# A change to a kernel

A Trainium2 kernel in raw Bass. Each change is traced through the code before it is run; then its result is given, and at the end why.

## The inputs

From the reference program:

~~~python
kernel_name = 'mk_cond_seq_d1_seqx_r4_7206e9'
~~~

The reference program's inputs, by name, type and shape:

~~~text
x: float32 [16, 256, 256]
cond_1024: float32 [16, 256]
L0_cond_W_ada: float32 [256, 256]
L0_cond_b_ada: float32 [256]
L0_cond_ln1_g: float32 [256]
L0_cond_ln1_b: float32 [256]
L0_cond_Wqkv: float32 [3072, 256]
L0_cond_qn_g: float32 [64]
L0_cond_qn_b: float32 [64]
L0_cond_kn_g: float32 [64]
L0_cond_kn_b: float32 [64]
L0_cond_Wout: float32 [256, 1024]
L0_cond_mlp_g: float32 [256]
L0_cond_mlp_b: float32 [256]
L0_cond_Wgate: float32 [8, 256]
L0_cond_fc1s: float32 [8, 1024, 256]
L0_cond_b1s: float32 [8, 1024]
L0_cond_fc2s: float32 [8, 256, 1024]
L0_cond_b2s: float32 [8, 256]
~~~

## The kernel

This version passes the check below. Parts that the changes do not touch are left out, as marked.

~~~python
import numpy as np
import concourse.bass as bass
from concourse import mybir
from contextlib import ExitStack
F32 = mybir.dt.float32
F32R = mybir.dt.float32r
BF16 = mybir.dt.bfloat16
I32 = mybir.dt.int32
U32 = mybir.dt.uint32
ALU = mybir.AluOpType
ACT = mybir.ActivationFunctionType
AX = mybir.AxisListType
P = 128
B, N, D = 16, 256, 256
H, HD = 16, 64
E, DD = 8, 1024
# ... lines 17 to 19 left out
TT = N // P
DC = D // P
HC = DD // P
UNITS = H // 2
GU = UNITS // 2
GW = GU * 2 * HD
TILES = TOK // P
KT = CAP // P
# ... lines 28 to 33 left out
FIRST_LOOPED, LAST_LOOPED = 2, B - 3
CHUNKS = {(7, 0): ("q", 0), (7, 1): ("k", 0), (0, 0): ("q", 1), (0, 1): ("k", 1), (1, 0): ("v", 0), (1, 1): ("v", 1),
          (3, 0): ("q", 0), (3, 1): ("k", 0), (4, 0): ("q", 1), (4, 1): ("k", 1), (5, 0): ("v", 0), (5, 1): ("v", 1)}
ODD_STEPS = (0, 1, 7)
def group_of(b, hp):
    return b * 2 + (3 if hp == 7 else 1 if hp in ODD_STEPS else 2)
def batch_slots(b):
# ... lines 41 to 47 stand in the diff
def make_counts():
    table, slots = {}, []
    totals = {}
    def hit(kind, b, key):
        totals[kind] = totals.get(kind, 0) + 1
        table[kind, b, key] = totals[kind]
    for b in range(-1, B + 1):
        cur, nxt, prv = 0 <= b < B, b + 1 < B, 1 <= b <= B
        for hp, pos, name, who in batch_slots(b):
# ... lines 57 to 63 stand in the diff
            if live:
                hit("newton", b, hp)
# ... lines 66 to 77 stand in the diff
    if isinstance(b, int):
        return COUNTS[kind, b, key]
    first, second = COUNTS[kind, FIRST_LOOPED, key], COUNTS[kind, FIRST_LOOPED + 1, key]
    step = second - first
    assert COUNTS[kind, LAST_LOOPED, key] == first + step * (LAST_LOOPED - FIRST_LOOPED)
    return b * step + (first - step * FIRST_LOOPED)
def bank_free(b, key):
# ... lines 85 to 87 left out
    who, count = COUNTS["free", bi, key]
# ... lines 89 to 94 left out
def slot_bank(b, key):
    return COUNTS["bank", b if isinstance(b, int) else FIRST_LOOPED, key]
def has_second(b):
    return not isinstance(b, int) or b + 2 < B
# ... lines 99 to 106 left out
class Need:
    def __init__(self, eng):
        self.eng = eng
    def __call__(self, sem, count):
        if isinstance(count, int) and count <= 0:
            return
        self.eng.wait_ge(sem, count)
def over_batches(eng, batch):
    batch(-1, cur=False, nxt=True, prv=False)
    batch(0, cur=True, nxt=True, prv=False)
    batch(1, cur=True, nxt=True, prv=True)
    with eng.Fori(FIRST_LOOPED, LAST_LOOPED + 1) as b:
        batch(b, cur=True, nxt=True, prv=True)
    batch(B - 2, cur=True, nxt=True, prv=True)
    batch(B - 1, cur=True, nxt=False, prv=True)
    batch(B, cur=False, nxt=False, prv=True)
def build(nc, x, condT, w_adaT, vecs, w_qk, w_vT, w_outT, w_gateT, experts, b2s, consts, out):
    ctx = ExitStack()
    with ctx:
# ... lines 126 to 130 left out
        def sem(name):
            return ctx.enter_context(nc.semaphore(name))
        rows_dram = nc.dram_tensor("rows_dram", [TOK, ROW], F32, kind="Internal").ap()
        NV = vecs.shape[1]
        NCON = consts.shape[1]
        vec = sb("vec", [P, NV])
        con = sb("con", [P, NCON])
        LN1_G, LN1_B, B_ADA, MLP_G, MLP_B, GQ, BQ, GK, BK = 0, 2, 4, 6, 8, 10, 11, 12, 13
# ... lines 139 to 148 left out
        logit = sb("logit", [P, TILES, E])
        NH = 4 * GU * 2
        tok = sb("tok", [P, TT, D])
# ... lines 152 to 167 left out
        bias1 = sb("bias1", [P, DC, B])
# ... lines 169 to 171 left out
        wo_hi = sb("wo_hi", [P, UNITS, D], F32R)
        wo_lo = sb("wo_lo", [P, UNITS, D], F32R)
        wg_sb = sb("wg_sb", [P, DC, E])
        x_sb = sb("x_sb", [P, TT, D])
        xr_sb = sb("xr_sb", [P, TT, D])
        xh = sb("xh", [P, TT, D])
        hT = sb("hT", [P, DC, N])
        hT_hi = sb("hT_hi", [P, DC, N], F32R)
        hT_lo = sb("hT_lo", [P, DC, N], F32R)
# ... lines 181 to 183 left out
        qn = [sb(f"qn{i}", [P, 4, GW]) for i in range(2)]
        ssum = sb("ssum", [P, NH])
        V = [sb(f"V{i}", [P, TT, GW]) for i in range(2)]
        qkT = [sb(f"qkT{i}", [P, 2 * N]) for i in range(2)]
# ... lines 188 to 195 left out
        o_hi = sb("o_hi", [P, UNITS, N], F32R)
        o_lo = sb("o_lo", [P, UNITS, N], F32R)
        tokT = sb("tokT", [P, DC, N])
# ... lines 199 to 226 left out
        index = sb("index", [P, E * KT], I32)
# ... lines 228 to 256 left out
        pq = ps("pq", [P, 512])
        ch = [ps(f"ch{i}", [P, 512]) for i in range(2)]
# ... lines 259 to 268 left out
        x_in = sem("x_in")
        xr_in = sem("xr_in")
        tok_out = sem("tok_out")
# ... lines 272 to 276 left out
        bias1_ready = sem("bias1_ready")
# ... lines 278 to 283 left out
        qk_transposed = sem("qk_transposed")
        qk_evacuated = sem("qk_evacuated")
# ... lines 286 to 293 left out
        q_evacuated = sem("q_evacuated")
# ... lines 295 to 297 left out
        o_split = sem("o_split")
        wo_ready = sem("wo_ready")
        slot_filled = sem("slot_filled")
        act_read = sem("act_read")
        dve_read = sem("dve_read")
        chunk_summed = sem("chunk_summed")
        var_ready = sem("var_ready")
        log_var_done = sem("log_var_done")
        guess_ready = sem("guess_ready")
        rstd_ready = sem("rstd_ready")
# ... lines 308 to 313 stand in the diff
        pool_step = sem("pool_step")
        free_sem = {"act": act_read, "dve": dve_read}
        class Chain:
            def __init__(self, eng, semaphore, base=0):
                self.eng, self.sem, self.base, self.n = eng, semaphore, base, 0
# ... lines 319 to 324 left out
            def __call__(self, ins):
                self.n += 1
                ins.then_inc(self.sem, 1)
                self.eng.wait_ge(self.sem, self.count())
# ... lines 329 to 381 left out
        def three_passes(psum, l_hi, l_lo, r_hi, r_lo, first, last):
            nc.tensor.matmul(psum, l_lo, r_hi, start=first, stop=False)
            nc.tensor.matmul(psum, l_hi, r_lo, start=False, stop=False)
            return nc.tensor.matmul(psum, l_hi, r_hi, start=False, stop=last)
# ... lines 386 to 394 left out
        def w_lo_wait(eng, layer, e):
            if isinstance(e, int) and e == 0:
                eng.wait_ge((first_w1_lo_ready, first_w2_lo_ready)[layer - 1], 1)
            else:
                eng.wait_ge((w1_lo_ready, w2_lo_ready)[layer - 1], e)
# ... lines 400 to 407 left out
        def store_rows(sp, b):
# ... lines 409 to 411 left out
            sp.dma_start(r[:, 0:D].rearrange("(t p) d -> p t d", p=P), xh2[:, :, :]).then_inc(row_out, 16)
# ... lines 413 to 464 left out
        def phase23_scalar(act, power_guess):
# ... lines 466 to 473 left out
            def tokens(e):
                act.wait_ge(g_transposed, e)
                act.wait_ge(gT_lo_ready, e)
                for dst in (gT_hi, gT):
                    for c in range(DC):
                        ins = nc.scalar.activation(dst[:, c, :], mx[:, c * CAP:(c + 1) * CAP], ACT.Identity,
                                                   bias=vec[:, MLP_B + c:MLP_B + c + 1], scale=vec[:, MLP_G + c:MLP_G + c + 1])
# ... lines 481 to 484 left out
            nc.scalar.activation(gT[:, 0, :], ch[0][:, :], ACT.Identity,
                                 bias=vec[:, MLP_B:MLP_B + 1], scale=vec[:, MLP_G:MLP_G + 1]).then_inc(first_full, 1)
# ... lines 487 to 489 left out
            def expert(e, pair, par):
                for hc in range(HC):
# ... lines 492 to 495 left out
                    nc.scalar.activation(yT[:, hc % 2, :], ch[hc % 2][:, :], ACT.Gelu_apprx_tanh, bias=b1).then_inc(gelu_done, 1)
# ... lines 497 to 501 left out
        def phase23_tensor(pe):
# ... lines 503 to 540 left out
            def expert(e, pair, par):
# ... lines 542 to 554 left out
                if not is_last(e):
                    pe.wait_ge(gathered[1 - par], (next_pair(pair, par) + 1 - par) * (16 * KT))
# ... lines 557 to 562 left out
                for k in range(KT):
                    if not (isinstance(e, int) and e == 0):
                        pe.wait_ge(fc2_read, (e - 1) * KT + k + 1)
                    for hc in range(HC):
# ... lines 567 to 569 left out
                        ins = three_passes(fc2_bank[k], yT_hi[:, hc, rows], yT_lo[:, hc, rows], w2_hi[par][:, hc, :], w2_lo[par][:, hc, :],
                                           hc == 0, hc == HC - 1)
                    ins.then_inc(fc2_done, 1)
            over_experts(pe, expert)
# ... lines 574 to 580 stand in the diff
            dve.wait_ge(exp_done, 1)
            chain(V_.tensor_reduce(top[:, :], gates[:, :, :], AX.X, ALU.add))
            chain(V_.reciprocal(top[:, :], top[:, :]))
            V_.tensor_tensor(gates[:, :, :], gates[:, :, :], top3, ALU.mult).then_inc(gates_ready, 1)
# ... lines 585 to 634 left out
            V_.tensor_tensor(rank[:, :, :], rank_a[:, :, :], above[:, :, :], ALU.add).then_inc(rank_ready, 1)
# ... lines 636 to 652 left out
            V_.tensor_tensor(flat(w1_lo), w1, flat(w1_hi).bitcast(F32), ALU.subtract).then_inc(first_w1_lo_ready, 1)
            dve.wait_ge(w2_hi_ready, 1)
            V_.tensor_tensor(flat(w2_lo[0]), w2, flat(w2_hi[0]).bitcast(F32), ALU.subtract).then_inc(first_w2_lo_ready, 1)
# ... lines 656 to 667 left out
            V_.tensor_copy(index[:, :], pq[:, 0:E * KT]).then_inc(index_ready, 1)
            dve.wait_ge(b2_in, 16)
            def low_part(lo, full, hi, ready):
                V_.tensor_tensor(lo, full, hi.bitcast(F32), ALU.subtract).then_inc(ready, 1)
            dve.wait_ge(first_transposed, 1)
            V_.tensor_scalar(gT[:, 1, :], ch[1][:, :], vec[:, MLP_G + 1:MLP_G + 2], vec[:, MLP_B + 1:MLP_B + 2],
                             ALU.mult, ALU.add).then_inc(first_other_full, 1)
# ... lines 675 to 679 left out
            V_.tensor_tensor(gT_lo[:, 0, :], gT[:, 0, :], gT_hi[:, 0, :].bitcast(F32), ALU.subtract).then_inc(gT_lo_ready, 1)
            def expert(e, pair, par):
# ... lines 682 to 699 left out
                for k in range(KT):
# ... lines 701 to 703 left out
                    b2 = b2_sb[:, e, :] if isinstance(e, int) else flat(b2_sb)[:, bass.ds(e * D, D)]
                    w = row_w[:, par, k:k + 1]
                    V_.tensor_tensor(ysum[:, k % 2, :], fc2_bank[k], b2, ALU.add).then_inc(fc2_read, 1)
# ... lines 707 to 715 stand in the diff
            def batch(b, cur, nxt, prv):
                if has_second(b):
                    need(xh_ready, b + 2)
# ... lines 719 to 725 stand in the diff
                if cur:
                    src = (x[bass.ds(b, 1)].rearrange("o (t p) d -> p (o t) d", p=P)
                           if not isinstance(b, int) else x[b].rearrange("(t p) d -> p t d", p=P))
                    sp.dma_start(xr_sb[:, :, :], src).then_inc(xr_in, 16)
# ... lines 730 to 733 left out
        def _(sp):
            sp.dma_start(x_sb[:, :, :], x[0].rearrange("(t p) d -> p t d", p=P)).then_inc(x_in, 16)
# ... lines 736 to 739 left out
            sp.dma_start(vec[:, :], vecs).then_inc(cond_in, 16)
# ... lines 741 to 750 left out
        def _(pool):
            need = Need(pool)
            def refine(b, hp, extra=0):
                count = through("newton", b, hp) + extra
                n = NH + 4
                dst, v, y, a = rstd[1 if hp == 0 else 0][:, 0:n], var[:, 0:n], guess[:, 0:n], na[:, 0:n]
                need(guess_ready, count)
                nc.gpsimd.tensor_tensor(a, y, y, ALU.mult).then_inc(pool_step, 1)
                need(pool_step, count * 3 - 2)
                nc.gpsimd.tensor_tensor(a, a, v, ALU.mult).then_inc(pool_step, 1)
                need(pool_step, count * 3 - 1)
# ... lines 762 to 767 stand in the diff
            nc.gpsimd.memset(three_halves[:, :], 1.5).then_inc(ones_ready, 1)
            need(ones_ready, 1)
            need(centring_parts, 4)
            pool.wait_ge(con_in, 16)
            nc.gpsimd.tensor_tensor(centring[:, :], centring[:, :], ident, ALU.add).then_inc(centring_ready, 1)
            refine(-1, 0)
            for c in range(DC):
# ... lines 775 to 780 stand in the diff
                    par = (hp + 1) % 2
                    if (cur and hp > 0) or (hp == 0 and prv):
                        need(inverse_ready, u)
# ... lines 784 to 797 stand in the diff
        def _(act):
            need = Need(act)
            def power_guess(b, hp, extra=0):
                count = through("newton", b, hp) + extra
                n = NH + 4
                need(var_ready, count)
                need(rstd_ready, count - 1)
                nc.scalar.activation(log_var[:, 0:n], var[:, 0:n], ACT.Ln, scale=2.0).then_inc(log_var_done, 1)
                need(log_var_done, count)
                nc.scalar.activation(guess[:, 0:n], log_var[:, 0:n], ACT.Exp, scale=-0.5).then_inc(guess_ready, 1)
# ... lines 808 to 810 left out
            nc.scalar.activation(sig[:, :, :], condT_sb[:, :, :], ACT.Exp, scale=-1.0).then_inc(cond_exp_done, 1)
            def weights_high(g, a):
                for c in range(DC):
                    act.wait_ge(w_centred, (2 * g + a) * DC + c + 1)
                    nc.scalar.activation(split_qk(w_hi, g, a, c), centred_qk(a, c), ACT.Copy).then_inc(wqk_hi_ready, 1)
            def value_weights_high():
                act.wait_ge(wv_in, DC * 16)
                for c in range(DC):
                    nc.scalar.activation(w_hi[:, c, 2 * H * HD:], raw_v(c), ACT.Copy).then_inc(wv_hi_ready, 1)
            def chunk(b, hp, pos):
                key = (hp, pos)
                bank = ch[slot_bank(b, key)]
                name, t = CHUNKS[key]
                g = group_of(b, hp)
# ... lines 825 to 838 stand in the diff
                    ahead = (cur and nxt) or (cur and hp < UNITS - 1) or (nxt and hp == UNITS - 1)
                    live = (hp, 0) in CHUNKS and (cur if hp < 2 else nxt)
# ... lines 841 to 864 stand in the diff
                        nc.scalar.activation(tokT[:, :, :].rearrange("p c n -> p (c n)"),
                                             ch[slot_bank(b, (6, 0))][:, :], ACT.Copy).then_inc(act_read, 1)
# ... lines 867 to 878 stand in the diff
                        need(inverse_ready, u - 1)
                        for g in range(2 * TT):
# ... lines 881 to 898 stand in the diff
        def _(dve):
            need = Need(dve)
# ... lines 901 to 903 left out
            for r in range(2):
                for c in range(2):
                    nc.vector.memset(centring[r * HD:(r + 1) * HD, c * HD:(c + 1) * HD], -1.0 / HD if r == c else 0.0).then_inc(centring_parts, 1)
            def silu_of_condition():
# ... lines 908 to 910 left out
                nc.vector.tensor_tensor(silu[:, :, :], sig[:, :, :], condT_sb[:, :, :], ALU.mult).then_inc(silu_ready, 1)
# ... lines 912 to 914 left out
                nc.vector.tensor_scalar(q_vec[:, :], vec[:, GQ:GQ + 2], -HD ** -0.5, None, ALU.mult).then_inc(q_vec_ready, 1)
            def shift():
# ... lines 917 to 920 left out
                ins.then_inc(bias1_ready, 1)
            def low_parts(g, a):
                for c in range(DC):
                    dve.wait_ge(wqk_hi_ready, (2 * g + a) * DC + c + 1)
                    nc.vector.tensor_tensor(split_qk(w_lo, g, a, c), centred_qk(a, c), split_qk(w_hi, g, a, c).bitcast(F32),
                                            ALU.subtract).then_inc(wqk_lo_ready, 1)
            def split_wout(pair):
                dve.wait_ge(wsmall_in, 32)
                nc.vector.tensor_copy(wo_hi[:, pair, :], wo_sb[:, pair, :]).then_inc(wo_ready, 1)
                dve.wait_ge(wo_ready, 2 * pair + 1)
                nc.vector.tensor_tensor(wo_lo[:, pair, :], wo_sb[:, pair, :], wo_hi[:, pair, :].bitcast(F32), ALU.subtract).then_inc(wo_ready, 1)
            def row_stats(rows, at):
                for t in range(TT):
                    ins = nc.vector.bn_stats(bn[:, at + t, :], rows[:, t, :])
                ins.then_inc(dve_step, 1)
                chain.n += 1
                dve.wait_ge(dve_step, chain.count())
                nc.vector.memset(held_v[:, :], 0.0)
                for t in range(TT):
                    ins = nc.vector.bn_aggr(mv[:, at + t, :], bn[:, at + t, :])
                chain(ins)
            def token_rows(b):
                need(rstd_ready, through("newton", b, 4))
                need(row_out, (b - 1) * 16)
                for t in range(TT):
                    ins = nc.vector.tensor_scalar(xh2[:, t, :], tok[:, t, :], mv[:, 2 + t, 0:1],
                                                  rstd[0][:, NH + 2 + t:NH + 3 + t], ALU.subtract, ALU.mult)
                ins.then_inc(xh2_ready, 1)
            def normalise(b, hp):
# ... lines 950 to 958 stand in the diff
                                                  factors[:, NH + t:NH + t + 1], ALU.subtract, ALU.mult)
                ins.then_inc(xh_ready, 1)
            def last_stats():
                row_stats(tok, 2)
                nc.vector.tensor_scalar(var[:, NH + 2:NH + 4], mv[:, 2:4, 1], 0.5, 0.5 * EPS, ALU.mult, ALU.add).then_inc(var_ready, 1)
            def last_rows():
# ... lines 965 to 969 left out
                ins.then_inc(xh2_ready, 1)
            def head_sums(b, hp, pos):
                name, t = CHUNKS[hp, pos]
                c = 2 * t + pos
                need(act_read, through("act", b, (hp, pos)))
                nc.vector.tensor_reduce(ssum[:, c * 8:(c + 1) * 8],
                                        sq[c % 2][:, :].rearrange("p (h d) -> p h d", d=HD), AX.X, ALU.add).then_inc(chunk_summed, 1)
            need(x_in, 16)
            row_stats(x_sb, 0)
# ... lines 979 to 997 stand in the diff
                        need(attended, u - 2)
                        nc.vector.tensor_copy(probT[:, :], mx[:, :]).then_inc(probT_ready, 1)
                    if (cur and hp > 0) or (hp == 0 and prv):
# ... lines 1001 to 1012 stand in the diff
                            nc.vector.tensor_scalar(var[:, NH:NH + 4], mv[:, :, 1], 0.5, 0.5 * EPS, ALU.mult, ALU.add)
                        if cur if hp == 1 else nxt:
# ... lines 1015 to 1051 stand in the diff
                            need(slot_filled, through("slot", b, (1, 2)))
# ... lines 1053 to 1069 stand in the diff
            def counted(b, cur, nxt, prv):
                before = chain.n
                if not isinstance(b, int):
# ... lines 1073 to 1080 left out
        def _(pe):
# ... lines 1082 to 1100 left out
            def take_bank(b, key):
                free = bank_free(b, key)
                if free:
                    need(free_sem[free[0]], free[1])
                return ch[slot_bank(b, key)]
            def chunk(b, hp, pos):
                bank = take_bank(b, (hp, pos))
                name, t = CHUNKS[hp, pos]
                if pos == 0:
                    need(hT_split, b + 1 if hp < 2 else b + 2)
                if isinstance(b, int) and b < 0 and pos == 0:
                    if hp == 3:
                        need(wqk_lo_ready, 2)
                    if hp == 5:
                        need(wv_lo_ready, DC)
                    if hp == 7:
                        need(wqk_lo_ready, 6)
                if isinstance(b, int) and b < 0 and pos == 1 and hp in (3, 7):
                    need(wqk_lo_ready, 4 if hp == 3 else 8)
                col = "qkv".index(name) * H * HD + (GW if hp in ODD_STEPS else 0)
                for c in range(DC):
                    ins = three_passes(bank[:, :], hT_hi[:, c, t * P:(t + 1) * P], hT_lo[:, c, t * P:(t + 1) * P],
                                       w_hi[:, c, col:col + GW], w_lo[:, c, col:col + GW], c == 0, c == DC - 1)
                ins.then_inc(slot_filled, 1)
            def scores(u, par):
                need(lo_ready, u + 1)
                need(prob_ready, u)
                for it in range(TT):
                    for q_part, k_part in ((qk_lo, qk_hi), (qk_hi, qk_lo), (qk_hi, qk_hi)):
                        for hh in range(2):
                            rows = slice(hh * HD, (hh + 1) * HD)
                            at = (hh * TT + it) * N
# ... lines 1133 to 1138 stand in the diff
                        ins = nc.tensor.transpose(bank[:, c * N + t * P:c * N + (t + 1) * P], rows[:, t, c * P:(c + 1) * P], ident)
                ins.then_inc(slot_filled, 1)
            def batch(b, cur, nxt, prv):
                for hp in range(UNITS):
# ... lines 1143 to 1147 left out
                        centre_weights(1, 0)
                        centre_weights(1, 1)
                    live = (hp, 0) in CHUNKS and (cur if hp < 2 else nxt)
# ... lines 1151 to 1156 stand in the diff
                        ins.then_inc(qk_transposed, 1)
                    behind = (cur and hp > 1) or (hp < 2 and prv)
                    if behind:
# ... lines 1160 to 1162 left out
                        for hh in range(2):
                            for jt in range(TT):
                                for it in range(TT):
                                    at = (hh * TT + it) * N + jt * P
                                    to = (hh * TT + jt) * N + it * P
                                    ins = nc.tensor.transpose(mx[:, to:to + P], pr[:, at:at + P], ident)
                        ins.then_inc(prob_transposed, 1)
                    if live:
# ... lines 1171 to 1180 stand in the diff
                        i = (hp - 2) % GU
                        gpar = ((hp - 2) // GU) % 2
                        if i == 0:
                            need(act_read, through("act", b, (1, 1)) if hp == 6 else through("act", b, (0, 0)) - 1)
                        for jt in range(TT):
                            for hh in range(2):
                                at = (hh * TT + jt) * N
# ... lines 1188 to 1194 stand in the diff
                    if hp == 1 and nxt:
# ... lines 1196 to 1221 stand in the diff
    import concourse.bacc as bacc
    from concourse.bass_utils import run_bass_kernel_spmd
    a = {k.removeprefix("L0_cond_"): np.asarray(v) for k, v in inputs.items()}
# ... lines 1225 to 1259 left out
~~~

## The check

Each version is built for the chip and then run in the instruction-level simulator with its race detector on. The run must end, and the outputs must be finite and agree with the reference within bounds. A version can fail by a data race, a semaphore race, a deadlock, NaN or inf, wrong values, a read of memory that it has not written, or a refusal by the build. The simulator fills memory that was never written with NaN and refuses most reads of bytes that still belong to an earlier tile. The race detector takes semaphore waits and drains, with what follows from them, as order. Queue order serves between TensorE's matmuls and transposes, except in the row-tile case below; on another engine it does not order a compute instruction's write after an earlier compute instruction's read, whatever the distance. It also counts as data races, when nothing orders them, two engines on one PSUM bank and 32-partition quadrant, reads included; two matmuls from different row tiles of one tiling mode into one bank and quadrant; and two Pool instructions in which different Q7 cores both read or both write the same 16 partitions, the cores being counted from each operand's start partition. A wait on an engine's compute instruction covers its earlier compute instructions. Most reads of SBUF or PSUM bytes last written under another tensor's name are refused, padding included.

## Change 1, to the kernel above

~~~diff
--- before.py
+++ after.py
@@ -41,7 +41,9 @@
     cur, nxt, prv = 0 <= b < B, b + 1 < B, 1 <= b <= B
     out = [(hp, pos, name, "act") for (hp, pos), (name, _) in CHUNKS.items() if (cur if hp < 2 else nxt)]
     if prv:
-        out += [(1, 3, "wout", "dve"), (6, 0, "tokT", "act"), (6, 1, "gate", "dve")]
+        out += [(2, 0, "wout_second", "dve"), (6, 0, "tokT", "act"), (6, 1, "gate", "dve")]
+    if cur:
+        out += [(6, 2, "wout_first", "dve")]
     if nxt:
         out += [(1, 2, "xT", "act")]
     return sorted(out)
@@ -57,7 +59,10 @@
             key = (hp, pos)
             hit("slot", b, key)
             hit(who, b, key)
-            slots.append((b, key, who))
+            if name == "gate":
+                slots[-1] = (b, (6, 0), who, key)
+            else:
+                slots.append((b, key, who, key))
             if name in ("q", "k"):
                 hit("chunk", b, key)
         for hp, live in ((0, cur or b < 0), (4, nxt or prv)):
@@ -66,12 +71,11 @@
         for kind, live in (("x_loaded", nxt), ("xr_loaded", cur), ("tok_stored", prv)):
             if live:
                 hit(kind, b, 0)
-    for n, (b, key, who) in enumerate(slots):
-        table["bank", b, key] = n % 2
-        table["index", b, key] = n
+    for n, (b, key, who, last) in enumerate(slots):
+        table["bank", b, key] = table["bank", b, last] = n % 2
         if n >= 2:
-            pb, pkey, pwho = slots[n - 2]
-            table["free", b, key] = (pwho, table[pwho, pb, pkey])
+            pb, _, pwho, plast = slots[n - 2]
+            table["free", b, key] = (pwho, table[pwho, pb, plast])
     return table
 COUNTS = make_counts()
 def through(kind, b, key):
@@ -308,6 +312,7 @@
         inverse_ready = sem("inverse_ready")
         hT_split = sem("hT_split")
         qn_ready = sem("qn_ready")
+        qn_others_ready = sem("qn_others_ready")
         xh_ready = sem("xh_ready")
         xh2_ready = sem("xh2_ready")
         dve_step = sem("dve_step")
@@ -574,7 +579,7 @@
         def phase23_vector(dve, chain, last_rows):
             V_ = nc.vector
             thr_i = kept[:, 3:4].bitcast(I32)
-            dve.wait_ge(dve_read, 2 * B)
+            dve.wait_ge(dve_read, 3 * B)
             chain(V_.tensor_reduce(top[:, :], logit[:, :, :], AX.X, ALU.max))
             top3 = top[:, :].rearrange("p (t o) -> p t o", o=1).to_broadcast([P, TILES, E])
             V_.tensor_tensor(gates[:, :, :], logit[:, :, :], top3, ALU.subtract).then_inc(logits_ready, 1)
@@ -707,9 +712,9 @@
                     dve.wait_ge(fc2_read, e * KT + k + 1)
                     V_.tensor_scalar(yout[par][:, k, :], ysum[:, k % 2, :], w, None, ALU.mult).then_inc(y_ready, 1)
             over_experts(dve, expert)
-        def times_rstd(par, c):
+        def times_rstd(eng, par, c):
             r = rstd[par][:, c * 8:(c + 1) * 8].rearrange("p (h o) -> p h o", o=1).to_broadcast([P, 8, HD])
-            return nc.vector.tensor_tensor(qn[par][:, c, :].rearrange("p (h d) -> p h d", d=HD),
+            return eng.tensor_tensor(qn[par][:, c, :].rearrange("p (h d) -> p h d", d=HD),
                                      raw[:, c, :].rearrange("p (h d) -> p h d", d=HD), r, ALU.mult)
         def sync_batch(sp):
             need = Need(sp)
@@ -719,7 +724,7 @@
                     sp.dma_start(x_sb[:, :, :], x[bass.ds(b + 2, 1)].rearrange("o (t p) d -> p (o t) d", p=P)
                                  if not isinstance(b, int) else x[b + 2].rearrange("(t p) d -> p t d", p=P)).then_inc(x_in, 16)
                 if prv:
-                    need(dve_read, through("dve", b, (1, 3)))
+                    need(dve_read, through("dve", b, (2, 0)))
                     dst = (out[bass.ds(b - 1, 1)].rearrange("o (t p) d -> p (o t) d", p=P)
                            if not isinstance(b, int) else out[b - 1].rearrange("(t p) d -> p t d", p=P))
                     sp.dma_start(dst, tok[:, :, :]).then_inc(tok_out, 16)
@@ -762,6 +767,7 @@
                 nc.gpsimd.tensor_tensor(a, three_halves[:, 0:n], a, ALU.subtract).then_inc(pool_step, 1)
                 need(pool_step, count * 3)
                 need(qn_ready, b * 2 + (0 if hp == 0 else 1))
+                need(qn_others_ready, (b * 2 + (0 if hp == 0 else 1)) * 2)
                 need(xh_ready, xh_before(b, hp))
                 need(xh2_ready, rows_before(b, hp) + extra)
                 nc.gpsimd.tensor_tensor(dst, a, y, ALU.mult).then_inc(rstd_ready, 1)
@@ -775,6 +781,12 @@
                 pool.wait_ge(wv_hi_ready, c + 1)
                 ins = nc.gpsimd.tensor_tensor(w_lo[:, c, 2 * H * HD:], raw_v(c), w_hi[:, c, 2 * H * HD:].bitcast(F32), ALU.subtract)
                 ins.then_inc(wv_lo_ready, 1)
+            def scale(b, hp, c):
+                g = b * 2 + (1 if hp == 0 else 2)
+                par = 1 if hp == 0 else 0
+                need(rstd_ready, through("newton", b, hp))
+                need(qk_transposed, (g - 1) * GU)
+                times_rstd(nc.gpsimd, par, c).then_inc(qn_others_ready, 1)
             def batch(b, cur, nxt, prv):
                 for hp in range(UNITS):
                     u = b * UNITS + hp
@@ -784,14 +796,21 @@
                         pr = prob[(hp - 1) % 2][:, :].rearrange("p (g n) -> p g n", n=N)
                         r = inverse[(hp - 1) % 2][:, :].rearrange("p (g o) -> p g o", o=1).to_broadcast([P, 2 * TT, N])
                         nc.gpsimd.tensor_tensor(pr, pr, r, ALU.mult).then_inc(normalised, 1)
+                    if hp == 1 and cur:
+                        refine(b, 0)
+                        scale(b, 0, 2)
+                    if hp == 5 and (nxt or prv) and not (isinstance(b, int) and b == B):
+                        refine(b, 4)
+                    if hp == 5 and nxt:
+                        scale(b, 4, 2)
+                    if hp == 2 and cur:
+                        scale(b, 0, 3)
+                    if hp == 6 and nxt:
+                        scale(b, 4, 3)
                     if (cur and nxt) or (cur and hp < UNITS - 1) or (nxt and hp == UNITS - 1):
                         need(hi_ready, u + 2)
                         need(scored, u)
                         nc.gpsimd.tensor_tensor(qk_lo[par][:, :], qkT[par][:, :], qk_hi[par][:, :].bitcast(F32), ALU.subtract).then_inc(lo_ready, 1)
-                    if hp == 1 and cur:
-                        refine(b, 0)
-                    if hp == 5 and (nxt or prv) and not (isinstance(b, int) and b == B):
-                        refine(b, 4)
             over_batches(pool, batch)
             phase23_pool(pool, refine)
         @block.scalar
@@ -825,14 +844,25 @@
                 need(slot_filled, through("slot", b, key))
                 if name != "v":
                     c = 2 * t + pos
-                    need(qn_ready, g)
+                    need(qn_ready if c < 2 else qn_others_ready, g if c < 2 else 2 * g)
                     nc.scalar.activation(raw[:, c, :], bank[:, :], ACT.Copy)
                     need(chunk_summed, through("chunk", b, key) - 2)
                     nc.scalar.activation(sq[c % 2][:, :], bank[:, :], ACT.Square).then_inc(act_read, 1)
                 else:
                     need(attended, (g - 1) * GU)
                     nc.scalar.activation(V[1 if hp in ODD_STEPS else 0][:, t, :], bank[:, :], ACT.Copy).then_inc(act_read, 1)
+            def shifted_rows(b):
+                need(slot_filled, through("slot", b, (1, 2)))
+                need(bias1_ready, 1)
+                need(hT_split, b + 1)
+                bank = ch[slot_bank(b, (1, 2))]
+                for c in range(DC):
+                    bias = (bias1[:, c, b + 1:b + 2] if isinstance(b, int) else bias1[:, c, bass.ds(b + 1, 1)])
+                    ins = nc.scalar.activation(hT[:, c, :], bank[:, c * N:(c + 1) * N], ACT.Identity,
+                                               bias=bias, scale=vec[:, LN1_G + c:LN1_G + c + 1])
+                ins.then_inc(act_read, 1)
             def batch(b, cur, nxt, prv):
+                entry = isinstance(b, int) and b < 0
                 for hp in range(UNITS):
                     u = b * UNITS + hp
                     par = (hp + 1) % 2
@@ -841,24 +871,26 @@
                     if ahead:
                         need(qk_transposed, u + 2)
                         need(lo_ready, u)
-                        if isinstance(b, int) and b < 0:
+                        if entry:
                             need(q_vec_ready, 1)
                         nc.scalar.activation(qkT[par][:, 0:N], pq[:, 0:N], ACT.Identity,
                                              bias=q_vec[:, 1:2], scale=q_vec[:, 0:1]).then_inc(q_evacuated, 1)
-                    if isinstance(b, int) and b < 0 and hp == 1:
+                    if hp == 0 and cur:
+                        chunk(b - 1, UNITS - 1, 1)
+                    if (hp - 1, 1) in CHUNKS and (cur if hp <= 2 else nxt):
+                        chunk(b, hp - 1, 1)
+                    if entry and hp == 1:
                         weights_high(0, 0)
-                    if isinstance(b, int) and b < 0 and hp == 2:
+                        shifted_rows(b)
+                    if entry and hp == 2:
                         weights_high(0, 1)
                         value_weights_high()
-                    if isinstance(b, int) and b < 0 and hp == 5:
+                    if entry and hp == 5:
                         weights_high(1, 0)
-                    if hp == 1 and cur:
-                        power_guess(b, 0)
-                    if hp == 5 and (nxt or prv) and not (isinstance(b, int) and b == B):
-                        power_guess(b, 4)
-                    if isinstance(b, int) and b < 0 and hp == 5:
-                        weights_high(1, 1)
-                    if live:
+                    if hp == 2 and nxt and not entry:
+                        shifted_rows(b)
+                    values = hp in (1, 5)
+                    if live and not values:
                         chunk(b, hp, 0)
                     if hp == 6 and prv:
                         need(slot_filled, through("slot", b, (6, 0)))
@@ -867,12 +899,22 @@
                     if (cur and hp > 1) or (hp < 2 and prv):
                         need(attended, u - 1)
                         if hp == 2 and prv:
-                            need(slot_filled, through("slot", b, (1, 3)))
+                            need(slot_filled, through("slot", b - 1, (6, 2)))
+                        if hp == 6 and prv:
+                            need(slot_filled, through("slot", b, (2, 0)))
                         nc.scalar.activation(o_hi[:, (hp - 2) % UNITS, :], av[:, 0:N], ACT.Copy).then_inc(o_hi_ready, 1)
+                    if live and values:
+                        chunk(b, hp, 0)
                     if ahead:
                         need(qk_evacuated, u + 2)
                         need(scored, u)
                         nc.scalar.activation(qk_hi[par][:, :], qkT[par][:, :], ACT.Copy).then_inc(hi_ready, 1)
+                    if hp == 1 and cur:
+                        power_guess(b, 0)
+                    if hp == 5 and (nxt or prv) and not (isinstance(b, int) and b == B):
+                        power_guess(b, 4)
+                    if entry and hp == 5:
+                        weights_high(1, 1)
                     if cur:
                         need(max_ready, u + 1)
                         need(prob_transposed, u - 1)
@@ -881,18 +923,6 @@
                             ins = nc.scalar.activation(prob[hp % 2][:, g * N:(g + 1) * N], sc[:, g * N:(g + 1) * N], ACT.Exp,
                                                        bias=m[hp % 2][:, g:g + 1], scale=-1.0, accum_out=row_sum[hp % 2][:, g:g + 1])
                         ins.then_inc(prob_ready, 1)
-                    if live:
-                        chunk(b, hp, 1)
-                    if hp == 1 and nxt:
-                        need(slot_filled, through("slot", b, (1, 2)))
-                        need(bias1_ready, 1)
-                        need(hT_split, b + 1)
-                        bank = ch[slot_bank(b, (1, 2))]
-                        for c in range(DC):
-                            bias = (bias1[:, c, b + 1:b + 2] if isinstance(b, int) else bias1[:, c, bass.ds(b + 1, 1)])
-                            ins = nc.scalar.activation(hT[:, c, :], bank[:, c * N:(c + 1) * N], ACT.Identity,
-                                                       bias=bias, scale=vec[:, LN1_G + c:LN1_G + c + 1])
-                        ins.then_inc(act_read, 1)
             over_batches(act, batch)
             phase23_scalar(act, power_guess)
         @block.vector
@@ -950,9 +980,13 @@
                 g = b * 2 + (1 if hp == 0 else 2)
                 need(rstd_ready, through("newton", b, hp))
                 need(qk_transposed, (g - 1) * GU)
-                for c in range(4):
-                    ins = times_rstd(1 if hp == 0 else 0, c)
+                for c in range(2):
+                    ins = times_rstd(nc.vector, 1 if hp == 0 else 0, c)
                 ins.then_inc(qn_ready, 1)
+            def split_rows(b):
+                need(act_read, through("act", b, (1, 2)))
+                chain(nc.vector.tensor_copy(hT_hi[:, :, :], hT[:, :, :]))
+                nc.vector.tensor_tensor(hT_lo[:, :, :], hT[:, :, :], hT_hi[:, :, :].bitcast(F32), ALU.subtract).then_inc(hT_split, 1)
             def input_rows(factors):
                 for t in range(TT):
                     ins = nc.vector.tensor_scalar(xh[:, t, :], x_sb[:, t, :], mv[:, t, 0:1],
@@ -979,19 +1013,18 @@
             nc.vector.tensor_scalar(var[:, NH:NH + 2], mv[:, 0:2, 1], 0.5, 0.5 * EPS, ALU.mult, ALU.add).then_inc(var_ready, 1)
             need(rstd_ready, 1)
             input_rows(rstd[1])
+            def flat_rows(t):
+                return t[:, :, :].rearrange("p t d -> p (t d)")
             def batch(b, cur, nxt, prv):
                 last_entry = isinstance(b, int) and b == B
+                entry = isinstance(b, int) and b < 0
                 for hp in range(UNITS):
                     u = b * UNITS + hp
-                    if isinstance(b, int) and b < 0 and hp == 2:
+                    if entry and hp == 2:
                         silu_of_condition()
                         low_parts(0, 0)
                         shift()
-                    if hp == 2 and nxt:
-                        need(act_read, through("act", b, (1, 2)))
-                        chain(nc.vector.tensor_copy(hT_hi[:, :, :], hT[:, :, :]))
-                        nc.vector.tensor_tensor(hT_lo[:, :, :], hT[:, :, :], hT_hi[:, :, :].bitcast(F32), ALU.subtract).then_inc(hT_split, 1)
-                    if isinstance(b, int) and b < 0 and hp == 2:
+                        split_rows(b)
                         low_parts(0, 1)
                     if (cur and hp > 1) or (hp < 2 and prv):
                         need(prob_transposed, u - 1)
@@ -1001,12 +1034,18 @@
                         need(prob_ready, u)
                         need(normalised, u - 2)
                         nc.vector.reciprocal(inverse[(hp - 1) % 2][:, :], row_sum[(hp - 1) % 2][:, :]).then_inc(inverse_ready, 1)
+                    if (cur and nxt) or (cur and hp < UNITS - 1) or (nxt and hp == UNITS - 1):
+                        need(q_evacuated, u + 2)
+                        nc.vector.tensor_scalar(qkT[(hp + 1) % 2][:, N:2 * N], pq[:, N:2 * N], vec[:, GK:GK + 1], vec[:, BK:BK + 1],
+                                                ALU.mult, ALU.add).then_inc(qk_evacuated, 1)
+                    if hp == 2 and cur:
+                        normalise(b, 0)
                     if hp == 6 and nxt:
                         normalise(b, 4)
                     if hp in (1, 4, 5) and (cur if hp < 2 else nxt):
                         head_sums(b, hp - 1, 1)
                     if hp == 0 and cur:
-                        head_sums(b - 1, 7, 1)
+                        head_sums(b - 1, UNITS - 1, 1)
                     if (hp == 1 and cur) or (hp == 5 and (nxt or prv) and not last_entry):
                         need(rstd_ready, through("newton", b, hp - 1) - 1)
                         if hp == 5:
@@ -1015,37 +1054,44 @@
                             need(chunk_summed, through("chunk", b, (hp - 1, 1)))
                         ins = nc.vector.tensor_scalar(var[:, 0:NH], ssum[:, :], 0.5 / HD, 0.5 * EPS, ALU.mult, ALU.add)
                         ins.then_inc(var_ready, 1)
-                    if (cur and nxt) or (cur and hp < UNITS - 1) or (nxt and hp == UNITS - 1):
-                        need(q_evacuated, u + 2)
-                        nc.vector.tensor_scalar(qkT[(hp + 1) % 2][:, N:2 * N], pq[:, N:2 * N], vec[:, GK:GK + 1], vec[:, BK:BK + 1],
-                                                ALU.mult, ALU.add).then_inc(qk_evacuated, 1)
+                    if hp == 3 and prv:
+                        need(slot_filled, through("slot", b, (2, 0)))
+                        need(dve_read, through("dve", b - 1, (6, 2)))
+                        need(tok_out, (b - 1) * 16)
+                        need(xh2_ready, b - 1)
+                        nc.vector.tensor_tensor(flat_rows(tok), flat_rows(xr_sb), ch[slot_bank(b, (2, 0))][:, :], ALU.add).then_inc(dve_read, 1)
+                    if hp == 7 and cur:
+                        need(slot_filled, through("slot", b, (6, 2)))
+                        need(xr_in, (b + 1) * 16)
+                        nc.vector.tensor_tensor(flat_rows(xr_sb), flat_rows(xr_sb), ch[slot_bank(b, (6, 2))][:, :], ALU.add).then_inc(dve_read, 1)
+                    if hp == 7 and prv and not last_entry:
+                        token_rows(b)
                     if cur:
                         need(scored, u + 1)
                         need(prob_ready, u - 1)
                         nc.vector.tensor_reduce(m[hp % 2][:, :], sc[:, :].rearrange("p (g n) -> p g n", n=N), AX.X, ALU.min).then_inc(max_ready, 1)
-                    if hp in (0, 3, 4, 7) and (cur if hp < 2 else nxt):
-                        head_sums(b, hp, 0)
                     if (cur and hp > 1) or (hp < 2 and prv):
                         need(o_hi_ready, u - 1)
                         pair = (hp - 2) % UNITS
                         nc.vector.tensor_tensor(o_lo[:, pair, :], av[:, 0:N], o_hi[:, pair, :].bitcast(F32), ALU.subtract).then_inc(o_split, 1)
-                    if hp == 2 and prv:
-                        need(slot_filled, through("slot", b, (1, 3)))
-                        need(xr_in, b * 16)
-                        need(tok_out, (b - 1) * 16)
-                        need(xh2_ready, b - 1)
-                        nc.vector.tensor_tensor(tok[:, :, :].rearrange("p t d -> p (t d)"), xr_sb[:, :, :].rearrange("p t d -> p (t d)"),
-                                                ch[slot_bank(b, (1, 3))][:, :], ALU.add).then_inc(dve_read, 1)
+                    if hp == 2 and nxt and not entry:
+                        split_rows(b)
+                    if hp in (0, 3, 4, 7) and (cur if hp < 2 else nxt):
+                        head_sums(b, hp, 0)
+                    if hp == 3 and has_second(b):
+                        need(x_in, (b + 3) * 16)
+                        row_stats(x_sb, 0)
+                    if hp == 4 and prv:
+                        need(dve_read, through("dve", b, (2, 0)))
+                        if last_entry:
+                            last_stats()
+                        else:
+                            row_stats(tok, 2)
                     if hp == 6 and prv:
                         need(slot_filled, through("slot", b, (6, 1)))
                         dst = (logit[:, (b - 1) * TT:b * TT, :].rearrange("p t e -> p (t e)") if isinstance(b, int)
                                else logit[:, :, :].rearrange("p t e -> p (t e)")[:, bass.ds((b - 1) * TT * E, TT * E)])
                         nc.vector.tensor_copy(dst, ch[slot_bank(b, (6, 1))][:, 0:TT * E]).then_inc(dve_read, 1)
-                    if isinstance(b, int) and b < 0 and hp == 5:
-                        low_parts(1, 0)
-                        low_parts(1, 1)
-                    if hp == 6 and prv and not last_entry:
-                        token_rows(b)
                     if hp == 6 and has_second(b):
                         need(rstd_ready, through("newton", b, 4))
                         if cur:
@@ -1053,17 +1099,9 @@
                         else:
                             need(slot_filled, through("slot", -1, (1, 2)))
                         input_rows(rstd[0])
-                    if hp == 2 and has_second(b):
-                        need(x_in, (b + 3) * 16)
-                        row_stats(x_sb, 0)
-                    if hp == 3 and prv:
-                        need(dve_read, through("dve", b, (1, 3)))
-                        if last_entry:
-                            last_stats()
-                        else:
-                            row_stats(tok, 2)
-                    if hp == 1 and cur:
-                        normalise(b, 0)
+                    if entry and hp == 5:
+                        low_parts(1, 0)
+                        low_parts(1, 1)
                     if isinstance(b, int) and b == 0:
                         split_wout(hp)
             per = 5
@@ -1133,6 +1171,13 @@
                             ins = nc.tensor.matmul(sc[:, at:at + N], q_part[par][rows, it * P:(it + 1) * P], k_part[par][rows, N:2 * N],
                                                    start=(q_part is qk_lo), stop=(q_part is qk_hi and k_part is qk_hi))
                 ins.then_inc(scored, 1)
+            def project(bank, pairs, last):
+                for pair in pairs:
+                    for t in range(TT):
+                        ins = three_passes(bank[:, t * D:(t + 1) * D], o_hi[:, pair, t * P:(t + 1) * P], o_lo[:, pair, t * P:(t + 1) * P],
+                                           wo_hi[:, pair, :], wo_lo[:, pair, :], pair % GU == 0 and t == 0, pair % GU == GU - 1 and t == TT - 1)
+                if last:
+                    ins.then_inc(slot_filled, 1)
             def transposed(bank, rows):
                 for c in range(DC):
                     for t in range(TT):
@@ -1151,6 +1196,7 @@
                     if ahead:
                         gpar, i = ((hp + 1) // GU) % 2, (hp + 1) % GU
                         need(qn_ready, b * 2 + (hp + 1) // GU + 1)
+                        need(qn_others_ready, 2 * (b * 2 + (hp + 1) // GU + 1))
                         need(qk_evacuated, u + 1)
                         for c, at in ((0, 0), (2, 1), (1, 2), (3, 3)):
                             ins = nc.tensor.transpose(pq[:, at * P:(at + 1) * P], qn[gpar][:, c, i * P:(i + 1) * P], ident)
@@ -1171,10 +1217,20 @@
                         chunk(b, hp, 0)
                     if hp == 6 and prv:
                         bank = take_bank(b, (6, 0))
-                        need(dve_read, through("dve", b, (1, 3)))
+                        need(dve_read, through("dve", b, (2, 0)))
                         transposed(bank, tok)
-                    if cur and hp in (2, 6):
-                        scores(u, hp % 2)
+                    if hp == 2 and prv:
+                        second = take_bank(b, (2, 0))
+                        need(o_split, u - 4)
+                        if isinstance(b, int) and b == 1:
+                            need(wo_ready, 2 * UNITS)
+                        project(second, (4, 5), False)
+                    if hp == 6 and cur:
+                        first = take_bank(b, (6, 2))
+                        need(o_split, u - 4)
+                        if isinstance(b, int) and b == 0:
+                            need(wo_ready, UNITS)
+                        project(first, (0, 1), False)
                     if behind:
                         need(probT_ready, u - 1)
                         need(o_split, u - 2)
@@ -1188,7 +1244,7 @@
                                 ins = nc.tensor.matmul(av[hh * HD:(hh + 1) * HD, 0:N], V[gpar][:, jt, i * P + hh * HD:i * P + (hh + 1) * HD],
                                                        probT[:, at:at + N], start=(jt == 0), stop=(jt == TT - 1))
                         ins.then_inc(attended, 1)
-                    if cur and hp not in (2, 6):
+                    if cur:
                         scores(u, hp % 2)
                     if live:
                         chunk(b, hp, 1)
@@ -1196,26 +1252,20 @@
                         bank = take_bank(b, (1, 2))
                         need(xh_ready, b + 2)
                         transposed(bank, xh)
-                    if hp == 1 and prv:
-                        bank = take_bank(b, (1, 3))
-                        need(o_split, u - 2)
-                        if isinstance(b, int) and b == 1:
-                            need(wo_ready, 2 * UNITS)
-                        for t in range(TT):
-                            for pair in range(UNITS):
-                                if t == 0 and pair == UNITS - 1:
-                                    need(o_split, u - 1)
-                                ins = three_passes(bank[:, t * D:(t + 1) * D], o_hi[:, pair, t * P:(t + 1) * P], o_lo[:, pair, t * P:(t + 1) * P],
-                                                   wo_hi[:, pair, :], wo_lo[:, pair, :], pair == 0, pair == UNITS - 1)
-                        ins.then_inc(slot_filled, 1)
                     if hp == 6 and prv:
-                        bank = take_bank(b, (6, 1))
+                        bank = ch[slot_bank(b, (6, 1))]
                         need(act_read, through("act", b, (6, 0)))
                         for t in range(TT):
                             for c in range(DC):
                                 ins = nc.tensor.matmul(bank[:, t * E:(t + 1) * E], tokT[:, c, t * P:(t + 1) * P], wg_sb[:, c, :],
                                                        start=(c == 0), stop=(c == DC - 1))
                         ins.then_inc(slot_filled, 1)
+                    if hp == 2 and prv:
+                        need(o_split, u - 2)
+                        project(second, (6, 7), True)
+                    if hp == 6 and cur:
+                        need(o_split, u - 2)
+                        project(first, (2, 3), True)
             over_batches(pe, batch)
             phase23_tensor(pe)
 def kernel(**inputs):
~~~

### Trace

1. Diff, hunk by hunk.
 - `batch_slots`: (1,3) wout leaves; (2,0) "wout_second" comes under `prv`, (6,2) "wout_first" under `cur`.
 - `make_counts`: gate (6,1) shares the bank of tokT (6,0); each slot carries a first and a last key.
 - New semaphore `qn_others_ready`; the phase 2 wait is `dve_read` 3*B.
 - `times_rstd` takes an engine; Pool scales chunks 2 and 3 of `qn`, Vector chunks 0 and 1.
 - Sync waits on (2,0) before storing `tok`.
 - Pool: `refine` moves before the `qk_lo` subtraction and gains a wait; `scale` is new.
 - Scalar: chunk (hp,1) moves to the next step; `shifted_rows` moves to step 2 (step 1 at entry); `power_guess` moves later.
 - Vector: `normalise`, `split_rows`, statistics and the two residual adds move.
 - TensorE: `project` splits the output product in two; `scores` sits in one place.

2. Slot order for a middle batch. Keys sort by (hp,pos): (0,0),(0,1),(1,0),(1,1),(1,2),(2,0),(3,0),(3,1),(4,0),(4,1),(5,0),(5,1),(6,0),(6,1),(6,2),(7,0),(7,1). That is 17 keys, and 16 slots once the gate merges: even, so bank parity repeats per batch. `slots[-1]` at (6,1) is (6,0), since it sorts directly before. Banks relative to (0,0): (1,2) 0, (2,0) 1, (3,0) 0, (5,1) 1, (6,0) 0, (6,2) 1, (7,0) 0, (7,1) 1. Entry batch: (1,2),(3,0)…(5,1),(7,0),(7,1) are 9 slots, n=0..8. Batch 0 lacks (2,0) and (6,0): 14 slots. Batch 1 starts at 23, batch 2 at 39; all later starts are odd. `slot_bank` for a loop index uses batch 2, which agrees.

3. TensorE issue order against slot order. In step 6: `take_bank` for (6,0), transposes, then `take_bank` for (6,2), project(0,1), then the gate, then project(2,3). The gate's `slot_filled` comes before that of (6,2), and sort order puts (6,1) before (6,2). In step 2: (2,0) alone. In step 1: (1,0),(1,1),(1,2). Counts match.

4. Freeing. (7,0) uses the bank of (6,0), freed by Vector's gate copy; (7,1) the bank of (6,2), freed by Vector's add at step 7. Dve hits in batch order: (2,0),(6,1),(6,2). Vector issues: step 3 add, step 6 gate copy, step 7 first add. Three per batch; total over 1..16 for the first two and 0..15 for the third is 3*16=48=3*B. Closed.

5. Act counts. Scalar order must follow sorted keys: (0,0),(0,1),(1,0),(1,1),(1,2),(3,0),(3,1),(4,0),(4,1),(5,0),(5,1),(6,0),(7,0),(7,1). New issue: step 0 runs chunk(b-1,7,1), then (0,0); step 1 (0,1) then (1,0); step 2 (1,1) and `shifted_rows`; step 3 (3,0); step 4 (3,1),(4,0); step 5 (4,1),(5,0); step 6 (5,1), then tokT; step 7 (7,0). Order holds. `(hp-1,1) in CHUNKS and (cur if hp <= 2 else nxt)` gives hp 1,2 on `cur` and 4,5,6 on `nxt`. Entry: `shifted_rows` at step 1 precedes the rest. For b=15, (7,1) is not live, and batch 16 has no `cur`. For batch 0, chunk(-1,7,1) runs. With b a loop expression, `chunk(b - 1, ...)` reaches `through("slot", b-1, …)`: at b=2 this is batch 1, and evaluating the line at FIRST_LOOPED-1 requires batch 1 on the line. Batch 1 and 2 both have full content, so COUNTS at 1 lies on the batch 2..13 line if the increments are equal; batch 1 end minus batch 2 end is one full batch. `slot_bank(b-1,…)` returns FIRST_LOOPED's bank, and batch 1's (7,1) is n=23+15=38, batch 2's 54: same parity.

6. Does the line hold for keys that batch 0 lacks? Only batches 1 and above matter for the loop. `through("slot", b - 1, (6, 2))` at b=2 needs batch 1: on the line. At b=1 the integer looks up batch 0, present since `cur`. `through("dve", b - 1, (6, 2))` likewise, and at b=16 it looks up batch 15, present.

7. Reads of a bank while another writes. (6,2) is filled across steps 6: TensorE writes its bank 1 while Scalar reads (6,0)'s bank 0. The gate writes bank 0 after `need(act_read, through("act", b, (6, 0)))`. Is (5,1)'s bank (1) free before (6,2)? free for (6,2) is slot n-2 = (5,1), act, read by Scalar at step 6 before tokT. For batch 0, slots …(5,0),(5,1),(6,2),(7,0): (6,2) follows (5,0). (7,0) then follows (5,1). Closed.

8. Accumulation in `project`. Start is `pair % GU == 0 and t == 0`, GU=4: first pair, t=0 clears the bank's bits; t=1 columns find clear bits and overwrite, as the Trainium skill's PSUM page states for a flagless matmul. In `three_passes` only the first carries start. Between project(first,(0,1)) and (2,3) TensorE writes other banks (av, sc, gate's bank). With (6,2) in bank 1 and the gate's `start=(c == 0)` in bank 0, no bits of the open group are cleared. For (2,0), step 2 has no live chunk, `live` needing (2,0) in CHUNKS, so nothing intervenes in its bank. Stop is on pair 3 (7), t=1 only.

9. Is `o_hi`/`o_lo` fresh for each pair? Vector's o_split at step hp handles pair (hp-2)%8, count: step u=8b+hp completes as u-1 (first at u=2). For (6,2) pairs 0,1 were split at steps 2,3, counts 8b+1, 8b+2; need(o_split,u-4)=8b+2. Pairs 2,3 at steps 4,5: counts 8b+4=u-2. For (2,0), u=8b+2: pairs 4,5 at steps 6,7 of b-1, counts 8b-3, 8b-2 = u-4. Pairs 6,7 at steps 0,1, counts 8b-1, 8b = u-2. Exact.

10. Overwrites of `o_hi`. Pair 0 is rewritten at step 2 of b under `need(slot_filled, through("slot", b - 1, (6, 2)))`; pair 4 at step 6 of b under (2,0). `o_lo` follows `o_hi_ready`. Could the (2,0) wait at step 6 block? The latest splits that (2,0) needs are step 1's. Pass.

11. `wo_ready` at b=0 asks UNITS=8 by step 6; `split_wout(hp)` in Vector step 0..3 gives 8 increments. For b=1, 16 by end of batch 0. Pairs 0-3 at 8. Pass.

12. Residual. Step 7 adds into `xr_sb` after `xr_in` (b+1)*16; step 3 of b+1 reads it under `dve_read` for (6,2). Sync's reload of `xr_sb`: the printed part shows `if prv:` wait for (2,0), then store, then `if cur:` load. The (2,0) Vector read of `xr_sb` is thus done before the load, for cur batches b≥1. At b=0 no previous. The load for b then serves step 7 of b; no wait on later steps, so no cycle. `tok` at step 3 is overwritten after tok_out (b-1)*16, TensorE's tokT transposes of the prior batch: gate copy at step 6 of the prior batch covers them in Vector's order, and `xh2_ready` b-1 covers `token_rows`, which moved to step 7.

13. `xh2` counts: `token_rows` at step 7, rstd[0] columns NH+2.. read then. refine(b+1,0) writes rstd[1], while refine(b,4) waits `xh2_ready` via `rows_before`, seen only in part. `mv[:,2+t]` is rewritten at step 4 of b+1. `row_stats(x_sb,0)` at step 3 writes mv[:,0:2] and bn; `var` for mv at step 5 (`hp == 5` branch) follows row_stats at steps 3 and 4. `input_rows` at step 6 reads them. Does `memset(held_v)` or the chain alter? `per = 5` chain total: row_stats twice is 2 each, split_rows one: 5. Entry: row_stats at step 3 is 2, split 1 and silu_of_condition 2; order changes do not matter to counts.

14. Sharing of `qn_others_ready`. Pool scale increments: per group 2; group g wants 2*g. Entry b=-1: scale(-1,4,·), g=-2+2=0, yields 2 in total at the end of g=0? Vector's `normalise` g=0 increments qn_ready to 1, and TensorE wants `b*2 + (hp+1)//4 + 1`: at b=-1, hp=7: -2+2+1=1, and others 2. Good. At b=0, hp=3: 0+1+1=2, others 4; scale(0,0) at steps 1,2. Scalar's raw guard: group g wants qn_ready g or others 2g, previous group's completion. group_of(-1,3)= -2+2=0, none. (7,·) at b=-1: -2+3=1, wants 1 and 2. Right. `refine` before rstd write: for (b,0) b*2 groups: need 2b qn, 4b others. rstd[1] was last read by group 2b-1, which is the 2b-th. Good.

15. Pool data: `scale` reads raw chunks 2,3, `rstd` and writes qn. Raw writes by Scalar precede via guess_ready → rstd_ready chain? power_guess(b,0) at step 1 follows chunk(0,1) in Scalar's queue, and refine waits `guess_ready`, a later Scalar instruction, covering its earlier ones; `var_ready` also. For 4: chunk (4,1) at step 5 precedes power_guess. Pool reads its own rstd under need(rstd_ready). WAR on qn: qk_transposed (g-1)*GU. All are SBUF, three operands legal on Pool.

16. Deadlock over the moved orders, step 1 middle batch. Scalar: qkT, (0,1), (1,0) after o_hi, qk_hi, power_guess awaiting var_ready; Vector gives var after head_sums(0,1), which awaits act_read (0,1), issued. Before that Vector does qkT evacuation (q_evacuated, earlier on Scalar). Var needs nothing later. Pool at step 1: prob normalise, refine, scale, then qk_lo. refine needs guess, available; qk_lo feeds TensorE scores(u+1). Fine. Step 2: Scalar (1,1), which TensorE issued after scores(u) at step 1; then `shifted_rows` waits (1,2), needing `xh_ready`, b+2, from step 6 prior. Vector step 2: normalise(b,0) before m; needs rstd_ready from Pool step 1; Pool's scale(b,0,3) at step 2. TensorE at step 3 needs qn_others 4b+4. Available. Is head_sums ordering right with chunk_summed: sq alternates by c%2 = pos, `through("chunk")-2`: (1,0) is "v", no wait. (0,0) awaits the sums two chunks earlier, (7,0)'s at Vector step 7 prior. head_sums(b,0,0) at the end of step 0; Scalar (0,0) issued at step 0 before o_hi. Pass.

17. Scalar step 0: chunk(b-1,7,1) needs slot (7,1), TensorE step 7 after scores; its bank is freed by Vector's (6,2) add at step 7, before Vector's `scored` wait. Vector's step 7 order: qkT, add, token_rows, then m. Add needs (6,2), filled at TensorE step 6. Pass. TensorE at step 7 take_bank for (7,0) needs gate copy, Vector step 6, placed after `scored`/o_split. Scalar step 7 chunk (7,0) precedes o_hi: TensorE issued (7,0) before attended. Pass. At step 5, values chunk (5,0) waits `attended` (g-1)*GU: g=2b+2 gives 8b+4; V[0]'s readers are steps hp 6..9 of the prior group, attended 8b through... step u gives u-1, so 8b+4 is at step 5 of the current batch, whose attended Scalar has waited as u-1=8b+4. Placement after o_hi matches. For (1,0), g=2b+1: 8b, u-1=8b. Good.

18. hT at step 2: Scalar overwrites hT under hT_split b+1, the prior split reader. split_rows overwrites hT_hi/lo, still read by TensorE chunks (0,·),(1,·) of the current batch: act_read for (1,2) means TensorE's `slot_filled` (1,2) had passed, after (1,1). Ordered. Entry: split_rows after low_parts(0,0) and shift(); Scalar `shifted_rows` at step 1 waits bias1_ready from Vector's shift, while shift follows low_parts(0,0), which awaits weights_high(0,0), issued earlier in Scalar step 1. silu needs earlier work. TensorE entry (3,0) needs hT_split b+2=1. Pass. Vector's entry low_parts(1,0),(1,1) at step 5 end: weights_high(1,1) sits after power_guess(-1,4), whose var comes from Vector step 5 earlier. Low parts feed TensorE (7,·). `wqk_hi_ready` order kept.

19. Vector step 6: `normalise(b,4)` needs rstd from Pool step 5; `input_rows` waits "slot" (1,2) for xh, in a printed-partial branch. xh read by transposes at step 1, fine. x_sb reload waits xh_ready b+2, unchanged.

20. Weighing. The riskiest new access is Vector's in-place add into `xr_sb` and its carry to the next batch, closed by `need(dve_read, through("dve", b, (2, 0)))` before the reload and `need(dve_read, through("dve", b - 1, (6, 2)))` before the read. Slot, bank and semaphore counts balance by hand over entry, loop and exit. Lines partly out of view (`xh_before`, `rows_before`) remain a residual risk. The forecast is that the version passes.

Verdict before the run: it passes the check (chance of passing: 77 in 100).

### Result

The version passed the check. It also gave the right result on a Trainium2 chip.

## Why change 1 passed

A near version failed with a data race:

~~~text
RaceCondition: Single-core race (core 0)
READ(logit) without proper synchronization with prior op WRITE(logit) which is DVE instruction #1223, but this READ is only synchronized with DVE instructions through #1221.
Prior Instruction I-3319 : DVE TensorCopy wait:S[slot_filled]>=272 out=[dt.float32@logit_set+240:[[256, 128], [1, 16]]] in=[dt.float32@ch1_set:[[512, 128], [1, 16]]]  update:S[dve_read]++1
Current Instruction I-3321 : DVE TensorReduce wait:S[dve_read]>=32 out=[dt.float32@top_set:[[32, 128], [1, 32]]] in=[dt.float32@logit_set:[[256, 128], [8, 32], [1, 8]]] op=AluOpType.max axis=AxisListType.X  update:S[dve_step]++1
~~~

From that version to this one:

~~~diff
--- before.py
+++ after.py
@@ -580,5 +580,5 @@
             V_ = nc.vector
             thr_i = kept[:, 3:4].bitcast(I32)
-            dve.wait_ge(dve_read, 2 * B)
+            dve.wait_ge(dve_read, 3 * B)
             chain(V_.tensor_reduce(top[:, :], logit[:, :, :], AX.X, ALU.max))
             top3 = top[:, :].rearrange("p (t o) -> p t o", o=1).to_broadcast([P, TILES, E])
~~~

Most easily broken is the hand-written wait at the start of `phase23_vector`, because the change adds a third `dve_read` increment. `batch_slots` now lists (2,0) and (6,1) under `prv` and (6,2) under `cur`. Batch 0 gives 1 increment, batches 1 to 15 give 3 each, and batch 16 gives 2: 1 + 45 + 2 = 48. The passing line is `dve.wait_ge(dve_read, 3 * B)`, and 3 × 16 = 48. The 48th increment belongs to the last gate copy into `logit`, so the wait covers every `logit` write.

The near version kept `2 * B`, which is 32. Batches 0 to 10 already give 31, so 32 is reached at the first add of batch 11. Its message names the consequence: the TensorReduce over `logit`, with `wait:S[dve_read]>=32`, races with TensorCopy #1223 at `logit_set+240`. That is the copy of batch 16, since (16−1)·2·8 = 240, and its `slot_filled>=272` equals the final slot count. The reader is ordered only through #1221, likely by other waits.

The deciding rule is in the message, and the Trainium skill's Vector engine page agrees: queue order alone does not make a Vector read after a Vector write safe. The near version's chip result is not run. The other counters (banks, `o_split`, `qn_others_ready`) also balance.

The trace in hindsight. Step 4 decided it: it counted the three increments, got 48 and matched `3*B`, which the near version's message confirms.

One statement in step 2 and one in step 17 are false and do not affect the verdict. Step 2: "all later starts are odd"; batch 15 starts at 247 and takes 7 slots, so batch 16 starts at 254, which is even; its banks are looked up by integer. Step 17: "V[0]'s readers are steps hp 6..9 of the prior group"; `gpar` is 0 for hp 2 to 5, so the readers are steps 2 to 5 of the current batch, and the 8b+4 bound still fits. Step 14 is loose where it says that (7,·) "wants 1 and 2": with c equal to 0 and 1 those two chunks wait only for `qn_ready` 1, and the `qn_others_ready` 2 is the wait of (0,0) and (0,1), the other chunks of that group.

Step 13 rested on `rows_before`, which is left out; step 20 admits that. The pass settles for the check the doubt over it and `xh_before`.

To carry over. When a change adds or moves increments on a shared semaphore, recount its total over the first, middle and last batches and compare it with every wait written as a constant, such as `3 * B`, even when the waiting engine is the one that increments.
